# A change to a kernel

A Trainium2 kernel in raw Bass. Each change is traced through the code before it is run; then its result is given, and at the end why.

## The inputs

From the reference program:

~~~python
kernel_name = 'mk_prb_d1_jaxref_r4_0816fc'
_drawn_inputs = setup_inputs
def setup_inputs(seed: int=0):
    np.random.seed(seed)
    _w = jnp.asarray
    def _L0_attn_setup():
        import jax, jax.numpy as jnp
        import numpy as np
        B, L, DM = (2, 256, 512)
        DIN, N, DTR, K = (512, 16, 128, 4)
        key = jax.random.key(seed)
        ks = jax.random.split(key, 8)
        s = lambda k, sh: jax.random.normal(k, sh, jnp.float32) * 0.02
        A = jnp.tile(jnp.arange(1, N + 1, dtype=jnp.float32)[None, :], (DIN, 1))
        return {'x': jax.random.normal(ks[0], (B, L, DM), jnp.float32), 'W_in': s(ks[1], (DM, 2 * DIN)), 'conv_w': s(ks[2], (DIN, DIN, K)), 'conv_b': jnp.zeros((DIN,), jnp.float32), 'W_x': s(ks[3], (DIN, DTR + 2 * N)), 'W_dt': s(ks[4], (DTR, DIN)), 'b_dt': jnp.zeros((DIN,), jnp.float32), 'A_log': jnp.log(A), 'D': jnp.ones((DIN,), jnp.float32), 'W_out': s(ks[5], (DIN, DM))}
    _L0_attn_in = _L0_attn_setup()
    def _L0_ffn_setup():
        import jax, jax.numpy as jnp
        import numpy as np
        E = 8
        TOP_K = 2
        D = 512
        M = 1792
        B, S = (2, 512)
        key = jax.random.key(seed)
        kx, kg, k1, k2, k3 = jax.random.split(key, 5)
        x = jax.random.normal(kx, (B, S, D), dtype=jnp.float32)
        gate_w = jax.random.normal(kg, (D, E), dtype=jnp.float32) / np.sqrt(D)
        w1 = jax.random.normal(k1, (E, D, M), dtype=jnp.float32) / np.sqrt(D)
        w2 = jax.random.normal(k2, (E, M, D), dtype=jnp.float32) / np.sqrt(M)
        w3 = jax.random.normal(k3, (E, D, M), dtype=jnp.float32) / np.sqrt(D)
        return {'x': x, 'gate_w': gate_w, 'w1': w1, 'w2': w2, 'w3': w3}
    _L0_ffn_in = _L0_ffn_setup()
    _d = {'L0_attn_x': _L0_attn_in['x'], 'L0_attn_W_in': _L0_attn_in['W_in'], 'L0_attn_conv_w': _L0_attn_in['conv_w'], 'L0_attn_conv_b': _L0_attn_in['conv_b'], 'L0_attn_W_x': _L0_attn_in['W_x'], 'L0_attn_W_dt': _L0_attn_in['W_dt'], 'L0_attn_b_dt': _L0_attn_in['b_dt'], 'L0_attn_A_log': _L0_attn_in['A_log'], 'L0_attn_D': _L0_attn_in['D'], 'L0_attn_W_out': _L0_attn_in['W_out'], 'L0_ffn_gate_w': _L0_ffn_in['gate_w'], 'L0_ffn_w1': _L0_ffn_in['w1'], 'L0_ffn_w2': _L0_ffn_in['w2'], 'L0_ffn_w3': _L0_ffn_in['w3']}
    _x0 = _d['L0_attn_x']
    _d['L0_attn_x'] = jax.random.normal(jax.random.fold_in(jax.random.key(seed), 1), (4, 1024, 512), dtype=_x0.dtype)
    del _x0
    return _d
def setup_inputs(seed=0):
    import zlib
    import numpy as np
    out = dict(_drawn_inputs(seed))
    spreads = {'L0_attn_conv_b': (0.0, 0.1), 'L0_attn_b_dt': (0.0, 2.0), 'L0_attn_D': (1.0, 0.6)}
    factors = {'L0_attn_W_x': 8.0, 'L0_attn_W_dt': 8.0, 'L0_attn_A_log': 41.875}
    for name, (base, spread) in spreads.items():
        noise = np.random.default_rng([zlib.crc32(name.encode()), seed]).standard_normal(out[name].shape)
        drawn = base * np.exp(spread * noise) if base else spread * noise
        out[name] = jnp.asarray(drawn.astype(out[name].dtype))
    for name, factor in factors.items():
        out[name] = (out[name] * factor).astype(out[name].dtype)
    return out
~~~

## The kernel

This version passes the check below. Parts that the changes do not touch are left out, as marked.

~~~python
from contextlib import ExitStack
import concourse.bass as bass
from concourse import mybir
F32 = mybir.dt.float32
I32 = mybir.dt.int32
U32 = mybir.dt.uint32
ACT = mybir.ActivationFunctionType
ALU = mybir.AluOpType
AX = mybir.AxisListType
ds = bass.ds
P = 128
BATCH, SEQ, DM = 4, 1024, 512
TOKENS = BATCH * SEQ
DC = DM // P
DIN, NST, DTR, KC = 512, 16, 128, 4
CC = DIN // P
NX = DTR + 2 * NST
HALF = 512
NH = SEQ // HALF
E, TOP = 8, 2
MH = 1792
TT = TOKENS // P
TPB = SEQ // P
SLOTS = 256
SH = SLOTS // P
SHIFT = 8
NT = (TOKENS * TOP - E) // SLOTS + E + 1
IDW = NT * SH
NF = MH // P // 2
HM = NF * P
PAIRS = CC // 2
ROWS = BATCH * PAIRS
GROUP = 9
PLAIN = 2 * NT - ROWS * GROUP
NK = ROWS * GROUP + PLAIN
assert PLAIN > 0 and 2 * (GROUP - 1) == NST
EPS = 1e-5
LOG_MAX = 80.0
def dram(nc, name, shape, dt=F32):
    return nc.dram_tensor(name, shape, dt, kind="Internal").ap()
def bcast(ap, shape):
    return ap.broadcast_to(shape)
def norm_and_route_logits(nc, t, d):
    GT = 4
    NG = TT // GT
    with ExitStack() as ctx:
        sb = lambda n, s, dt=F32: ctx.enter_context(nc.sbuf_tensor(n, s, dt))
        sem = lambda n: ctx.enter_context(nc.semaphore(n))
# ... lines 49 to 57 left out
        ptr = [ctx.enter_context(nc.psum_tensor(f"ptr{i}", [P, HALF], F32)) for i in range(4)]
# ... lines 59 to 74 left out
        def _(eng):
            for i in range(2):
                eng.dma_start(xin[i][:, :, :], x_v[i]).then_inc(x_in[i], 16)
            eng.dma_start(t.gate[:, :, :], d["gate_w"].rearrange("(c p) e -> p c e", p=P)).then_inc(t.gate_in, 16)
            eng.dma_start(t.conv_b[:, :], d["conv_b"]).then_inc(t.small_in, 16)
            eng.dma_start(t.b_dt[:, :], d["b_dt"]).then_inc(t.small_in, 16)
            eng.dma_start(t.D[:, :], d["D"]).then_inc(t.small_in, 16)
            eng.dma_start(t.A_log[:, :, :], d["A_log"].rearrange("(c p) n -> p c n", p=P)).then_inc(t.small_in, 16)
            eng.dma_start(t.W_in[:, :, :], d["W_in"].rearrange("(c p) n -> p c n", p=P)).then_inc(t.w_in, 16)
            with eng.Fori(0, NG // 2 - 1) as g:
                for i in range(2):
                    eng.wait_ge(xn_ready, (g * 2 + i + 1) * GT)
                    eng.dma_start(xin[i][:, :, :], x_v[ds(g * 2 + i + 2, 1)].rearrange("o p t c -> (o p) t c")).then_inc(x_in[i], 16)
            eng.dma_start(t.conv_w[:, :, :, :], d["conv_w"].rearrange("k (c p) o -> p k c o", p=P)).then_inc(t.w_in, 16)
            eng.dma_start(t.W_x[:, :, :], d["W_x"].rearrange("(c p) n -> p c n", p=P)).then_inc(t.w_in, 16)
            eng.dma_start(t.W_dt[:, :], d["W_dt"]).then_inc(t.w_in, 16)
        @block.vector
        def _(eng):
            def group(g, i):
# ... lines 94 to 102 left out
                eng.wait_ge(ln_step, base + GT + 1)
                eng.tensor_scalar(ve[:, :], mv[:, :, 1], EPS, None, ALU.add).then_inc(var_ready, 1)
                eng.wait_ge(std_ready, g * 2 + i + 1)
                eng.reciprocal(r0[:, :], sd[:, :]).then_inc(ln_step, 1)
# ... lines 107 to 124 left out
        def _(eng):
            eng.memset(t.ident[:, :], 0.0).then_inc(consts, 1)
            eng.memset(t.tri[:, :], 1.0).then_inc(consts, 1)
            eng.memset(t.ones[:, :], 1.0).then_inc(consts, 1)
            eng.wait_ge(consts, 3)
            eng.affine_select(out=t.ident[:, :], in_=t.ident[:, :], compare_op=ALU.not_equal, fill=1.0,
                              base=0, pattern=[[-1, P]], channel_multiplier=1).then_inc(t.const_ready, 1)
            eng.affine_select(out=t.tri[:, :], in_=t.tri[:, :], compare_op=ALU.is_gt, fill=0.0,
                              base=0, pattern=[[1, P]], channel_multiplier=-1).then_inc(t.const_ready, 1)
            eng.iota(t.tok_id[:, :], pattern=[[P, TT]], base=0, channel_multiplier=1).then_inc(t.const_ready, 1)
            eng.iota(t.num_i[:, :], pattern=[[1, NK + 1]], base=0, channel_multiplier=0).then_inc(t.const_ready, 1)
            eng.memset(t.zero_ids[:, :], 0).then_inc(t.const_ready, 1)
            eng.memset(t.xcT[:, :, 0:KC - 1], 0.0).then_inc(t.const_ready, 1)
            eng.memset(zero_row[:, :], 0.0).then_inc(t.const_ready, 1)
            eng.wait_ge(t.const_ready, 7)
            eng.dma_start(d["ids"].rearrange("(p w) o -> p (w o)", p=P), t.zero_ids[:, :]).then_inc(t.ids_zeroed, 16)
            for tile in range(TOKENS * TOP // SLOTS, NT):
                eng.dma_start(d["ys"][tile:tile + 1, :, :, :].rearrange("o (s p) h n -> (o p) s (h n)", p=P),
                              bcast(zero_row[:, :].unsqueeze(1), [P, SH, 2 * DM])).then_inc(ys_filled, 16)
            eng.wait_ge(ys_filled, (NT - TOKENS * TOP // SLOTS) * 16)
        @block.scalar
        def _(eng):
            def group(g, i):
                eng.wait_ge(var_ready, g * 2 + i + 1)
                eng.activation(sd[:, :], ve[:, :], ACT.Sqrt).then_inc(std_ready, 1)
                eng.wait_ge(xn_ready, (g * 2 + i + 1) * GT)
                eng.dma_start(xn_v[ds(g * 2 + i, 1)].rearrange("o p t c -> (o p) t c"), xno[i][:, :, :]).then_inc(xn_stored[i], 16)
                for c in range(DC):
                    eng.wait_ge(tr_ready, (g * 2 + i) * 4 + c + 1 + 8)
                    eng.activation(t.xnT[:, c, ds((g * 2 + i) * HALF, HALF)], ptr[c][:, :], ACT.Copy).then_inc(tr_copied, 1)
            with eng.Fori(0, NG // 2) as g:
                for i in range(2):
                    group(g, i)
            for i in range(2):
                eng.wait_ge(xn_stored[i], NG * 8 + 16)
        @block.tensor
        def _(eng):
            for i in range(2):
                eng.sem_inc(xn_stored[i], 16)
            eng.sem_inc(tr_ready, 8)
            eng.sem_inc(tr_copied, 4)
            eng.wait_ge(t.const_ready, 6)
            eng.wait_ge(t.gate_in, 16)
            def group(g, i):
                eng.wait_ge(xn_ready, (g * 2 + i + 1) * GT)
                for c in range(DC):
                    eng.wait_ge(tr_copied, (g * 2 + i) * 4 + c + 1)
                    for k in range(GT):
                        last = eng.transpose(ptr[c][:, k * P:(k + 1) * P], xno[i][:, k, c * P:(c + 1) * P], t.ident[:, :])
                    last.then_inc(tr_ready, 1)
            with eng.Fori(0, NG // 2) as g:
                for i in range(2):
                    group(g, i)
            eng.wait_ge(tr_copied, NG * 4 + 4)
            for i in range(TT):
                for c in range(DC):
                    last = eng.matmul(t.ps_lg[:, i * E:(i + 1) * E], t.xnT[:, c, i * P:(i + 1) * P], t.gate[:, c, :],
                                      start=(c == 0), stop=(c == DC - 1), skip_group_check=True)
            last.then_inc(t.logits_ready, 1)
def mamba_front(nc, t, d):
    JOBS = 36
    RING = 6
    XC_X = 12
    with ExitStack() as ctx:
        sb = lambda n, s, dt=F32: ctx.enter_context(nc.sbuf_tensor(n, s, dt))
        sem = lambda n: ctx.enter_context(nc.semaphore(n))
# ... lines 191 to 202 left out
        ring = [ctx.enter_context(nc.psum_tensor(f"front{i}", [P, HALF], F32)) for i in range(RING)]
        ps_rt = ctx.enter_context(nc.psum_tensor("ps_rt", [P, HALF], F32))
# ... lines 205 to 232 left out
        pieces = [(c, h) for c in range(CC) for h in range(NH)]
        def row(name, b, c, h):
            return d[name][ds(b * PAIRS + c // 2, 1), :, c % 2, h * HALF:(h + 1) * HALF].rearrange("o p n -> (o p) n")
        @block.tensor
        def _(eng):
            eng.wait_ge(r_mask, 1)
            eng.matmul(ps_rt[:, 0:TT * E], t.tri[:, :], t.mask[:, :, :].rearrange("p i e -> p (i e)"), start=True, stop=True)
            eng.matmul(ps_rt[:, TT * E:2 * TT * E], t.ones[:, :], t.mask[:, :, :].rearrange("p i e -> p (i e)"),
                       start=False, stop=True, skip_group_check=True).then_inc(r_count, 1)
            eng.wait_ge(t.w_in, 64)
            with eng.Fori(0, BATCH) as b:
# ... lines 244 to 249 left out
                def bank():
                    s, per, n = owner[(q - RING) % JOBS]
                    eng.wait_ge(s, b * per + n - (per if q < RING else 0))
                    return ring[q % RING]
                for m in range(2 * CC):
# ... lines 255 to 289 left out
        def _(eng):
            eng.wait_ge(t.a_step, 1)
            eng.activation(t.A[:, :].rearrange("p (c n) -> p c n", n=NST), t.A_log[:, :, :], ACT.Exp).then_inc(t.a_step, 1)
            eng.wait_ge(t.a_step, 2)
            eng.activation(t.A[:, :].rearrange("p (c n) -> p c n", n=NST), t.A[:, :].rearrange("p (c n) -> p c n", n=NST), ACT.Copy, scale=-1.0).then_inc(t.a_step, 1)
            eng.wait_ge(r_max, 1)
            eng.activation(t.prob[:, :, :], t.prob[:, :, :], ACT.Exp).then_inc(r_exp, 1)
            with eng.Fori(0, BATCH) as b:
                q = 0
# ... lines 299 to 325 left out
                for quad in range(0, 8, 4):
# ... lines 327 to 333 left out
                    for i in range(quad, quad + 4):
                        eng.wait_ge(abs_ready, b * 8 + i + 1)
                        eng.activation(ez[i % 4][:, :], ez[i % 4][:, :], ACT.Exp, scale=-1.0).then_inc(exp_ready, 1)
                    for i in range(quad, quad + 4):
                        eng.wait_ge(exp_ready, b * 8 + i + 1)
# ... lines 339 to 342 left out
        def _(eng):
# ... lines 344 to 352 left out
            eng.wait_ge(t.small_in, 64)
            eng.tensor_scalar(t.A_log[:, :, :], t.A_log[:, :, :], LOG_MAX, None, ALU.min).then_inc(t.a_step, 1)
            step = [0]
            def link(ins):
                step[0] += 1
                ins.then_inc(r_step, 1)
                eng.wait_ge(r_step, step[0])
# ... lines 360 to 493 left out
        def _(eng):
            with eng.Fori(0, BATCH) as b:
                for i, (m, h) in enumerate(pieces):
                    eng.wait_ge(sr_ready, b * 8 + i + 3)
                    eng.dma_start(row("sr", b, m, h), srp[i % 2][:, :]).then_inc(sr_out[i % 2], 16)
                for i, (m, h) in enumerate(pieces):
                    eng.wait_ge(xs_ready, b * 8 + i + 1)
                    eng.dma_start(row("xs", b, m, h), xsp[i % 2][:, :]).then_inc(xs_out[i % 2], 16)
                    if i >= 1:
                        eng.wait_ge(ud_ready, b * 8 + i)
                        eng.dma_start(row("ud", b, *pieces[i - 1]), udp[(i - 1) % 2][:, :]).then_inc(ud_out[(i - 1) % 2], 16)
                eng.wait_ge(ud_ready, b * 8 + 8)
                eng.dma_start(row("ud", b, *pieces[7]), udp[1][:, :]).then_inc(ud_out[1], 16)
                eng.wait_ge(act_freed, b * XC_X + XC_X)
                for r in range(PAIRS):
                    for s in range(2):
                        eng.dma_start(d["bc"][ds((b * PAIRS + r) * NST, NST), s, :],
                                      bcT[s * NST:(s + 1) * NST, :]).then_inc(bc_out, 16)
                for i, (m, h) in enumerate(pieces):
                    eng.wait_ge(delta_ready, b * 8 + i + 1 + 4)
                    eng.dma_start(row("delta", b, m, h), dlp[i % 4][:, :]).then_inc(delta_out[i % 4], 16)
                    eng.wait_ge(du_ready, b * 8 + i + 5)
                    eng.dma_start(row("du", b, m, h), dup[i % 4][:, :]).then_inc(du_out[i % 4], 16)
            eng.dma_start(d["bc"][ROWS * NST:ROWS * NST + 2, 0, :], bcT[0:2, :]).then_inc(bc_out, 16)
            eng.dma_start(d["bc"][ROWS * NST:ROWS * NST + 2, 1, :], bcT[2:4, :]).then_inc(bc_out, 16)
            for out in (sr_out, xs_out, ud_out, delta_out, du_out):
                for o in out:
                    eng.wait_ge(o, BATCH * 8 * 16 // len(out) + 16)
            eng.wait_ge(bc_out, BATCH * 64 + 96)
        @block.gpsimd
        def _(eng):
            eng.wait_ge(slots_ready, 1)
            eng.wait_ge(t.ids_zeroed, 16)
            n = 0
            for k in range(TOP):
                for i in range(TT):
                    eng.indirect_dma_start(out=d["ids"], out_offset=bass.IndirectOffsetOnAxis(ap=t.place[:, k, i:i + 1], axis=0),
                                           in_=t.tok_id[:, i:i + 1], in_offset=None).then_inc(t.ids_written, 16)
                    n += 16
            eng.wait_ge(t.ids_written, n)
            eng.dma_start(t.ids[:, :], d["ids"].rearrange("(p w) o -> p (w o)", p=P)).then_inc(t.ids_loaded, 16)
            eng.wait_ge(t.ids_loaded, 16)
def experts_and_scan(nc, t, d):
    LAG = 3
    TURN = 5
    HR = 4
    RING3 = [0, 1, 2, 0, 1, 2, 1]
    RING4 = [f % HR for f in range(NF)]
    CHUNK = 3 * DM
    AHEAD = 3
    F32R = mybir.dt.float32r
    SCAN = [("p", 0, 0), ("p", 1, 0), ("s", 0, 0), ("s", 0, 1), ("s", 1, 0), ("q", 0, 0), ("s", 1, 1), ("r", 0, 0),
            ("q", 1, 0), ("r", 1, 0)]
    NS = len(SCAN)
    STEPS = [2, 1, 2, 1, 2, 1, 1]
    assert sum(STEPS) == NS and len(STEPS) == NF
    done = {key: n + 1 for n, key in enumerate(SCAN)}
    with ExitStack() as ctx:
        sb = lambda n, s, dt=F32: ctx.enter_context(nc.sbuf_tensor(n, s, dt))
        sem = lambda n: ctx.enter_context(nc.semaphore(n))
        ps = lambda n: ctx.enter_context(nc.psum_tensor(n, [P, HALF], F32))
        raw = [sb(f"w_raw{i}", [P, CHUNK]) for i in range(3)]
        whi = [sb(f"w_hi{f}", [P, CHUNK], F32R) for f in range(NF)]
        wlo = [sb(f"w_lo{f}", [P, CHUNK], F32R) for f in range(NF)]
        delta = sb("delta_b", [P, 2, SEQ])
        du = sb("du_b", [P, 2, SEQ])
        y = sb("y_b", [P, 2, SEQ])
        dA = [sb(f"dA{i}", [P, 2, SEQ]) for i in range(2)]
        hs = [sb(f"h_states{i}", [P, 2, SEQ]) for i in range(2)]
        bc = [sb(f"bc{i}", [P, 2, SEQ]) for i in range(2)]
        xg = sb("xg", [P, SH, DM])
        xhi = sb("x_hi", [P, DC, SLOTS], F32R)
        xlo = sb("x_lo", [P, DC, SLOTS], F32R)
        hid = [sb(f"hidden{i}", [P, SLOTS]) for i in range(3)]
        hhi = [sb(f"h_hi{i}", [P, SLOTS], F32R) for i in range(HR)]
        hlo = [sb(f"h_lo{i}", [P, SLOTS], F32R) for i in range(HR)]
        og = sb("og", [P, SH, DM])
        idc = sb("ids_now", [P, SH], U32)
        ph = [ps(f"ph{i}") for i in range(HR)]
        po = [ps(f"po{i}") for i in range(SH)]
        px = [ps(f"px{i}") for i in range(2)]
        raw_in = [sem(f"raw_in{f}") for f in range(NF)]
        whi_done = sem("whi_done")
        w_ready = sem("w_ready")
        xg_in = sem("xg_in")
        xg_turned = sem("xg_turned")
        xhi_ready = sem("xhi_ready")
        xT_ready = sem("xT_ready")
        up_done = sem("up_done")
        tanh_done = sem("tanh_done")
        gate_step = sem("gate_step")
        val_done = sem("val_done")
        hhi_done = sem("hhi_done")
        hid_done = sem("hid_done")
        down_done = sem("down_done")
        out_copied = sem("out_copied")
        ys_out = sem("ys_out")
        ids_now = sem("ids_now_ready")
        row_in = sem("row_in")
        sr_in = sem("sr_in")
        bc_in = [sem(f"bc_in{i}") for i in range(2)]
        dA_ready = sem("dA_ready")
        scan_step = sem("scan_step")
        y_final = sem("y_final")
        y_out = sem("y_out")
        act_sync = sem("act_sync")
        pool_sync = sem("pool_sync")
        block = ctx.enter_context(nc.Block())
        def before(f, ring):
            same = [g for g in range(f) if ring[g] == ring[f]]
            if same:
                return same[-1] + NF
            return max(g for g in range(NF) if ring[g] == ring[f])
        def meta(eng, what, k, most):
            return eng.value_load(t.meta[0:1, what, ds(k, 1)], min_val=0, max_val=most)
        def all_steps(eng, body, row_start=None, row_end=None):
            with eng.Fori(0, BATCH) as b:
                with eng.Fori(0, PAIRS) as r:
                    row = b * PAIRS + r
                    if row_start:
                        row_start(row)
                    with eng.Fori(0, GROUP - 1) as j:
                        body(row * GROUP + j, (row, r, j), False, False)
                    body(row * GROUP + GROUP - 1, None, row, False)
                    if row_end:
                        row_end(row)
            with eng.Fori(0, PLAIN) as j:
                live = meta(eng, 2, ROWS * GROUP + j, 1)
                with eng.If(live > 0):
                    body(ROWS * GROUP + j, None, False, True)
        @block.sync
        def _(eng):
            def chunk(e, h, f):
                dst = raw[RING3[f]]
                at = h * HM + f * P
                for n, name in enumerate(("w1", "w3")):
                    eng.dma_start(dst[:, n * DM:(n + 1) * DM].rearrange("p (k m) -> p k m", m=P),
                                  d[name][ds(e, 1), :, ds(at, P)].rearrange("o (k p) m -> (o p) k m", p=P)).then_inc(raw_in[f], 16)
                eng.dma_start(dst[:, 2 * DM:3 * DM], d["w2"][ds(e, 1), ds(at, P), :].rearrange("o p n -> (o p) n")).then_inc(raw_in[f], 16)
            def weights(k, chunks):
                again = meta(eng, 1, k, 2)
# ... lines 635 to 645 left out
            def bc_load(m, i):
                eng.dma_start(bc[i][:, :, :].rearrange("p s n -> p (s n)"),
                              bcast(d["bc"][ds(m, 1), :, :].rearrange("o s n -> o (s n)"), [P, 2 * SEQ])).then_inc(bc_in[i], 16)
            def body(k, scan, final, plain):
                weights(k, [NF - 1])
                if scan is None:
                    weights(k + 1, range(NF - 1))
                    return
                row, r, j = scan
                at = (row * (GROUP - 1) + j) * NS + NS
                for chunks, i in (((0, 1, 2), 0), ((3, 4), 1), ((5,), None)):
                    if i is not None:
                        weights(k + 1, chunks)
                        eng.wait_ge(scan_step, at + done["q", i, 0])
                        bc_load(row * NST + j * 2 + 2 + i, i)
                    else:
                        weights(k + 1, chunks)
# ... lines 663 to 670 left out
            for i in range(2):
                eng.wait_ge(bc_in[i], 16 * (ROWS * NST // 2 + 1))
        @block.gpsimd
        def _(eng):
            def gather(k):
                tile = meta(eng, 4, k, NT - 1)
                eng.tensor_copy(idc[:, :], t.ids[:, ds(tile * SH, SH)]).then_inc(ids_now, 1)
                eng.wait_ge(ids_now, k + 1)
                eng.sem_inc(pool_sync, 1)
                for s in range(SH):
                    eng.indirect_dma_start(out=xg[:, s, :], out_offset=None, in_=d["xn"],
                                           in_offset=bass.IndirectOffsetOnAxis(ap=idc[:, s:s + 1], axis=0)).then_inc(xg_in, 16)
            def body(k, scan, final, plain):
                eng.wait_ge(xg_turned, k + 1)
                eng.sem_inc(pool_sync, 1)
                eng.wait_ge(xg_in, k * 32 + 32)
                eng.sem_inc(pool_sync, 1)
                gather(k + 1)
                if plain:
                    eng.wait_ge(xg_in, k * 32 + 64)
                    eng.sem_inc(pool_sync, 1)
            def row_start(row):
                for buf, name in ((delta, "delta"), (du, "du"), (y, "ud")):
                    eng.dma_start(buf[:, :, :], d[name][ds(row, 1), :, :, :].rearrange("o p c n -> (o p) c n")).then_inc(row_in, 16)
            def row_end(row):
                eng.wait_ge(scan_step, (row + 1) * (GROUP - 1) * NS + NS)
                eng.sem_inc(pool_sync, 1)
                eng.dma_start(dA[0][:, :, :], d["sr"][ds(row, 1), :, :, :].rearrange("o p c n -> (o p) c n")).then_inc(sr_in, 16)
                eng.wait_ge(y_final, row + 2)
                eng.sem_inc(pool_sync, 1)
                eng.dma_start(d["yg"][ds(row, 1), :, :, :].rearrange("o p c n -> (o p) c n"), y[:, :, :]).then_inc(y_out, 16)
                eng.wait_ge(y_out, row * 16 + 16)
                eng.sem_inc(pool_sync, 1)
            gather(0)
            all_steps(eng, body, row_start, row_end)
            eng.wait_ge(xg_in, (ROWS * GROUP + 1) * 32)
        @block.tensor
        def _(eng):
            eng.sem_inc(down_done, NF)
            def turn(k):
                eng.wait_ge(xg_in, k * 32 + 32)
                for c in range(DC):
                    for s in range(SH):
                        last = eng.transpose(px[c // 2][:, (c % 2) * SLOTS + s * P:(c % 2) * SLOTS + (s + 1) * P],
                                             xg[:, s, c * P:(c + 1) * P], t.ident[:, :])
                last.then_inc(xg_turned, 1)
            def up_waits(k, f):
                if f == 0:
                    eng.wait_ge(xT_ready, k * 2 + 2)
                eng.wait_ge(w_ready, k * NF + f + 1 + 1)
                eng.wait_ge(val_done, k * NF + before(f, RING4) + 1)
            def up(k, f):
                up_waits(k, f)
                for n in range(2):
                    for c in range(DC):
                        at = n * DM + c * P
                        for p, (w, x) in enumerate(((whi, xhi), (whi, xlo), (wlo, xhi))):
                            last = eng.matmul(ph[RING4[f]][:, n * SLOTS:(n + 1) * SLOTS], w[f][:, at:at + P], x[:, c, :],
                                              start=(n == 0 and c == 0 and p == 0), stop=(c == DC - 1 and p == 2),
                                              skip_group_check=True)
                last.then_inc(up_done, 1)
            def down_waits(k, f):
                eng.wait_ge(hid_done, k * NF + NF + f + 1)
                if f == 0:
                    eng.wait_ge(out_copied, k * SH + SH)
            def down(k, f):
                down_waits(k, f)
                for s in range(SH):
                    for p, (h, w) in enumerate(((hhi, whi), (hhi, wlo), (hlo, whi))):
                        last = eng.matmul(po[s][:, :], h[RING4[f]][:, s * P:(s + 1) * P], w[f][:, 2 * DM:3 * DM],
                                          start=(f == 0 and p == 0), stop=(f == NF - 1 and p == 2))
                last.then_inc(down_done, 1)
            def work(k):
                for f in range(NF + LAG):
                    if f < NF:
                        up(k, f)
                    if f == TURN:
                        turn(k + 1)
                    if f >= LAG:
                        down(k, f - LAG)
            def body(k, scan, final, plain):
                if plain:
                    work(k)
                    return
                live = meta(eng, 2, k, 1)
                with eng.If(live > 0):
                    work(k)
                with eng.Else():
                    eng.drain()
                    for f in range(NF + LAG):
                        if f < NF:
                            up_waits(k, f)
                            eng.sem_inc(up_done, 1)
                        if f == TURN:
                            eng.wait_ge(xg_in, k * 32 + 64)
                            eng.sem_inc(xg_turned, 1)
                        if f >= LAG:
                            down_waits(k, f - LAG)
                            eng.sem_inc(down_done, 1)
            turn(0)
            all_steps(eng, body)
        @block.scalar
        def _(eng):
            def split(k, f, again):
                with eng.If(again > 0):
                    eng.wait_ge(raw_in[f], k * 48 + 48)
                    eng.wait_ge(down_done, k * NF + f + 1)
                    eng.activation(whi[f][:, :], raw[RING3[f]][:, :], ACT.Copy).then_inc(whi_done, 1)
                with eng.Else():
                    eng.wait_ge(raw_in[f], k * 48 + 48)
                    eng.wait_ge(whi_done, k * NF + f + 1)
                    eng.sem_inc(whi_done, 1)
            def turned(k):
                eng.wait_ge(xg_turned, k + 1)
                eng.wait_ge(up_done, k * NF + 1)
                for i in range(2):
                    eng.activation(xhi[:, 2 * i:2 * i + 2, :].rearrange("p c n -> p (c n)"), px[i][:, :],
                                   ACT.Copy).then_inc(xhi_ready, 1)
            def tanh(k, f):
                eng.wait_ge(up_done, k * NF + f + 1 + 1)
                eng.wait_ge(hid_done, k * NF + before(f, RING3) + 1)
                eng.activation(hid[RING3[f]][:, :], ph[RING4[f]][:, 0:SLOTS], ACT.Tanh, scale=0.5).then_inc(tanh_done, 1)
            def hidden_hi(k, f):
                eng.wait_ge(val_done, k * NF + NF + f + 1)
                eng.wait_ge(down_done, k * NF + before(f, RING4) + 1)
                eng.activation(hhi[RING4[f]][:, :], hid[RING3[f]][:, :], ACT.Copy).then_inc(hhi_done, 1)
            def decay(scan, i, c):
                row, r, j = scan
                at = (row * (GROUP - 1) + j) * NS
                eng.wait_ge(scan_step, at + done["s", i, c])
                if i == 0 and c == 0:
                    eng.sem_inc(act_sync, 1)
                    eng.wait_ge(row_in, row * 48 + 48)
                    eng.sem_inc(act_sync, 1)
                    eng.wait_ge(y_final, row + 1)
                eng.sem_inc(act_sync, 1)
                eng.activation(dA[i][:, c, :], delta[:, c, :], ACT.Exp,
                               scale=t.A[:, ds((r * 2 + c) * NST + j * 2 + i, 1)]).then_inc(dA_ready, 1)
            def outputs(k, plain):
                tile = meta(eng, 4, k, NT - 1)
                half = meta(eng, 3, k, 1)
                eng.wait_ge(down_done, k * NF + 2 * NF)
                eng.wait_ge(ys_out, k * 16 + 16)
                for s in range(SH):
                    eng.activation(og[:, s, :], po[s][:, :], ACT.Copy).then_inc(out_copied, 1)
                eng.wait_ge(out_copied, k * SH + 2 * SH)
                eng.dma_start(d["ys"][ds(tile, 1), :, ds(half, 1), :].rearrange("o (s p) h n -> (o p) s (h n)", p=P),
                              og[:, :, :]).then_inc(ys_out, 16)
                if plain:
                    eng.wait_ge(ys_out, k * 16 + 32)
                    eng.sem_inc(act_sync, 1)
            WHEN = {0: (0, 0), 1: (0, 1), 2: (1, 0), 3: (1, 1)}
            def body(k, scan, final, plain):
                again = meta(eng, 1, k, 2)
                then = meta(eng, 1, k + 1, 2)
                for f in range(NF):
                    tanh(k, f)
                    if f < NF - AHEAD:
                        split(k, f + AHEAD, again)
                    else:
                        split(k + 1, f - (NF - AHEAD), then)
                    if scan is not None and f in WHEN:
                        decay(scan, *WHEN[f])
                    if f == NF - 1:
                        turned(k + 1)
                    hidden_hi(k, f)
                outputs(k, plain)
            one = meta(eng, 1, 0, 2)
            for f in range(AHEAD):
                split(0, f, one)
            turned(0)
            all_steps(eng, body)
            eng.wait_ge(ys_out, ROWS * GROUP * 16 + 16)
        @block.vector
        def _(eng):
            eng.sem_inc(val_done, NF)
            eng.sem_inc(hid_done, NF)
            eng.sem_inc(scan_step, NS)
            eng.sem_inc(out_copied, SH)
            eng.sem_inc(ys_out, 16)
            eng.sem_inc(y_final, 1)
            eng.sem_inc(up_done, 1)
            eng.sem_inc(whi_done, 1)
            eng.sem_inc(w_ready, 1)
            def split(k, f, again):
                with eng.If(again > 0):
                    eng.wait_ge(whi_done, k * NF + f + 1 + 1)
                    eng.tensor_tensor(wlo[f][:, :], raw[RING3[f]][:, :], whi[f][:, :].bitcast(F32),
                                      ALU.subtract).then_inc(w_ready, 1)
                with eng.Else():
                    eng.wait_ge(whi_done, k * NF + f + 1 + 1)
                    eng.wait_ge(w_ready, k * NF + f + 1)
                    eng.sem_inc(w_ready, 1)
            def turned(k):
                for i in range(2):
                    eng.wait_ge(xhi_ready, k * 2 + i + 1)
                    eng.tensor_tensor(xlo[:, 2 * i:2 * i + 2, :].rearrange("p c n -> p (c n)"), px[i][:, :],
                                      xhi[:, 2 * i:2 * i + 2, :].rearrange("p c n -> p (c n)").bitcast(F32),
                                      ALU.subtract).then_inc(xT_ready, 1)
            def gate(k, f):
                eng.wait_ge(tanh_done, k * NF + f + 1)
                eng.scalar_tensor_tensor(out=hid[RING3[f]][:, :], in0=hid[RING3[f]][:, :], scalar=1.0,
                                         in1=ph[RING4[f]][:, 0:SLOTS], op0=ALU.add, op1=ALU.mult).then_inc(gate_step, 1)
            def value(k, f):
                eng.wait_ge(gate_step, k * NF + f + 1)
                eng.scalar_tensor_tensor(out=hid[RING3[f]][:, :], in0=hid[RING3[f]][:, :], scalar=0.5,
                                         in1=ph[RING4[f]][:, SLOTS:2 * SLOTS], op0=ALU.mult, op1=ALU.mult).then_inc(val_done, 1)
            def hidden_lo(k, f):
                eng.wait_ge(hhi_done, k * NF + f + 1)
                eng.tensor_tensor(hlo[RING4[f]][:, :], hid[RING3[f]][:, :], hhi[RING4[f]][:, :].bitcast(F32),
                                  ALU.subtract).then_inc(hid_done, 1)
            def scan_one(scan, n):
                row, r, j = scan
                kind, i, c = SCAN[n]
                m = row * (GROUP - 1) + j
                at = m * NS + NS
                need = lambda *key: eng.wait_ge(scan_step, at + done[key])
                if kind == "p":
                    if i == 0:
                        eng.wait_ge(row_in, row * 48 + 48)
                    eng.wait_ge(bc_in[i], m * 16 + 16)
                    eng.wait_ge(scan_step, at - NS + done["r", i, 0])
                    ins = eng.tensor_tensor(hs[i][:, :, :], du[:, :, :], bcast(bc[i][:, 0:1, :], [P, 2, SEQ]), ALU.mult)
                elif kind == "s":
                    need("p", i, 0)
                    eng.wait_ge(dA_ready, m * 4 + i * 2 + c + 1)
                    ins = eng.tensor_tensor_scan(hs[i][:, c, :], dA[i][:, c, :], hs[i][:, c, :], 0.0, ALU.mult, ALU.add)
                elif kind == "q":
                    need("s", i, 1)
                    ins = eng.tensor_tensor(hs[i][:, :, :], hs[i][:, :, :], bcast(bc[i][:, 1:2, :], [P, 2, SEQ]), ALU.mult)
                else:
                    need("q", i, 0)
                    ins = eng.tensor_tensor(y[:, :, :], y[:, :, :], hs[i][:, :, :], ALU.add)
                ins.then_inc(scan_step, 1)
            def body(k, scan, final, plain):
                again = meta(eng, 1, k, 2)
                then = meta(eng, 1, k + 1, 2)
                n = 0
                for f in range(NF):
                    gate(k, f)
                    if f > 0:
                        hidden_lo(k, f - 1)
                    value(k, f)
                    if f == NF - 1:
                        turned(k + 1)
                        hidden_lo(k, f)
                    if f < NF - AHEAD:
                        split(k, f + AHEAD, again)
                    else:
                        split(k + 1, f - (NF - AHEAD), then)
                    if scan is not None:
                        for _ in range(STEPS[f]):
                            scan_one(scan, n)
                            n += 1
                    if final is not False and f == NF - 2:
                        eng.wait_ge(sr_in, final * 16 + 16)
                        flat = lambda v: v[:, :, :].rearrange("p c n -> p (c n)")
                        eng.scalar_tensor_tensor(out=flat(y), in0=flat(y), scalar=0.5, in1=flat(dA[0]),
                                                 op0=ALU.mult, op1=ALU.mult).then_inc(y_final, 1)
            one = meta(eng, 1, 0, 2)
            for f in range(AHEAD):
                split(0, f, one)
            turned(0)
            all_steps(eng, body)
def mamba_out_and_combine(nc, t, d):
    with ExitStack() as ctx:
        sb = lambda n, s, dt=F32: ctx.enter_context(nc.sbuf_tensor(n, s, dt))
        sem = lambda n: ctx.enter_context(nc.semaphore(n))
        NB = 4
# ... lines 940 to 948 left out
        pz = [ctx.enter_context(nc.psum_tensor(f"pz{i}", [P, DM], F32)) for i in range(NB)]
# ... lines 950 to 959 left out
        ROUNDS = TT // NB
        @block.sync
        def _(eng):
            eng.dma_start(wo[:, :, :], d["W_out"].rearrange("(c p) n -> p c n", p=P)).then_inc(wo_in, 16)
            with eng.Fori(0, BATCH) as b:
                for k in range(TPB):
                    i = k % NB
                    tile = b * TPB + k
                    eng.wait_ge(summed, tile + 1)
                    for buf, name in ((yg, "yg"), (xs, "xs")):
                        for r in range(PAIRS):
                            eng.dma_start(buf[i][:, 2 * r:2 * r + 2, :], d[name][ds(b * PAIRS + r, 1), :, :, k * P:(k + 1) * P].rearrange(
                                "o p c n -> (o p) c n")).then_inc(mm_in[i], 16)
                    eng.dma_start(xr[i][:, :], d["x"][ds(tile * P, P), :]).then_inc(mm_in[i], 16)
        @block.gpsimd
        def _(eng):
            with eng.Fori(0, ROUNDS) as r:
                for i in range(NB):
                    tile = r * NB + i
                    eng.wait_ge(summed, tile + 1)
                    eng.sem_inc(pool_sync, 1)
                    eng.tensor_copy(sl[i][:, :], t.slot[:, :, ds(tile, 1)].rearrange("p k o -> p (k o)")).then_inc(now, 1)
                    eng.tensor_copy(wg[i][:, :], t.wgt[:, :, ds(tile, 1)].rearrange("p k o -> p (k o)")).then_inc(now, 1)
                    eng.wait_ge(now, tile * 2 + 2)
                    eng.sem_inc(pool_sync, 1)
                    for k, buf in enumerate((e1, e2)):
                        eng.indirect_dma_start(out=buf[i][:, :], out_offset=None, in_=d["ys"].rearrange("t s h n -> (t s) (h n)"),
                                               in_offset=bass.IndirectOffsetOnAxis(ap=sl[i][:, k:k + 1], axis=0)).then_inc(e_in[i], 16)
        @block.tensor
        def _(eng):
            eng.sem_inc(summed, NB)
            for i in range(NB):
                eng.sem_inc(out_st[i], 16)
            eng.wait_ge(wo_in, 16)
            with eng.Fori(0, ROUNDS) as r:
                for i in range(NB):
                    eng.wait_ge(mm_in[i], r * 80 + 80)
                    eng.wait_ge(summed, r * NB + i + 1)
                    for c in range(CC):
                        eng.matmul(pz[i][:, :], yg[i][:, c, :], wo[:, c, :], start=(c == 0), stop=False, skip_group_check=True)
                    for c in range(CC):
                        last = eng.matmul(pz[i][:, c * P:(c + 1) * P], xs[i][:, c, :], t.ident[:, :], start=False,
                                          stop=(c == CC - 1), skip_group_check=True)
                    last.then_inc(proj, 1)
        @block.vector
        def _(eng):
            with eng.Fori(0, ROUNDS) as r:
                for i in range(NB):
                    tile = r * NB + i
                    eng.wait_ge(proj, tile + 1)
                    eng.wait_ge(mm_in[i], r * 80 + 80)
                    eng.wait_ge(out_st[i], r * 16 + 16)
                    eng.tensor_tensor(acc[i][:, :], xr[i][:, :], pz[i][:, :], ALU.add).then_inc(sum_step, 1)
                    eng.wait_ge(e_in[i], r * 32 + 32)
                    eng.wait_ge(now, tile * 2 + 2)
                    for n in range(4):
                        eng.wait_ge(sum_step, tile * 4 + n + 1)
                        ins = eng.scalar_tensor_tensor(out=acc[i][:, :], in0=(e1, e2)[n // 2][i][:, (n % 2) * DM:(n % 2 + 1) * DM],
                                                       scalar=wg[i][:, n // 2:n // 2 + 1], in1=acc[i][:, :],
                                                       op0=ALU.mult, op1=ALU.add)
                        ins.then_inc(sum_step if n < 3 else summed, 1)
        @block.scalar
        def _(eng):
            with eng.Fori(0, ROUNDS) as r:
                for i in range(NB):
                    tile = r * NB + i
                    eng.wait_ge(summed, tile + 1 + NB)
                    eng.dma_start(d["out"][ds(tile * P, P), :], acc[i][:, :]).then_inc(out_st[i], 16)
            for i in range(NB):
                eng.wait_ge(out_st[i], ROUNDS * 16 + 16)
class Shared:
    pass
def build(nc, d):
    d["xn"] = dram(nc, "xn_d", [TOKENS, DM])
    for name in ("sr", "xs", "ud", "delta", "du", "yg"):
        d[name] = dram(nc, f"{name}_d", [ROWS, P, 2, SEQ])
    d["bc"] = dram(nc, "bc_d", [ROWS * NST + 2, 2, SEQ])
    d["ids"] = dram(nc, "ids_d", [P * IDW, 1], U32)
    d["ys"] = dram(nc, "ys_d", [NT, SLOTS, 2, DM])
    with ExitStack() as ctx:
        sem = lambda n: ctx.enter_context(nc.semaphore(n))
        sb = lambda n, s, dt=F32: ctx.enter_context(nc.sbuf_tensor(n, s, dt))
        t = Shared()
        t.ident = sb("ident", [P, P])
        t.ones = sb("ones", [P, P])
        t.A = sb("A", [P, CC * NST])
# ... lines 1046 to 1058 left out
        with ExitStack() as front:
            fsb = lambda n, s, dt=F32: front.enter_context(nc.sbuf_tensor(n, s, dt))
# ... lines 1061 to 1092 left out
            t.ps_lg = front.enter_context(nc.psum_tensor("ps_lg", [P, HALF], F32))
# ... lines 1094 to 1097 left out
def kernel(**inputs):
# ... lines 1099 to 1119 left out
    for name, a in lay.items():
        a = np.ascontiguousarray(a)
        arrays[f"in_{name}"] = a
        d[name] = nc.dram_tensor(f"in_{name}", a.shape, mybir.dt.from_np(a.dtype), kind="ExternalInput").ap()
    d["out"] = nc.dram_tensor("out_0", (TOKENS, DM), F32, kind="ExternalOutput").ap()
# ... lines 1125 to 1128 left out
~~~

## The check

Each version is built for the chip and then run in the instruction-level simulator with its race detector on. The run must end, and the outputs must be finite and agree with the reference within bounds. A version can fail by a data race, a semaphore race, a deadlock, NaN or inf, wrong values, a read of memory that it has not written, or a refusal by the build. The simulator fills memory that was never written with NaN and refuses most reads of bytes that still belong to an earlier tile.

## Change 1, to the kernel above

~~~diff
--- before.py
+++ after.py
@@ -535,17 +535,19 @@
             eng.wait_ge(t.ids_loaded, 16)
 def experts_and_scan(nc, t, d):
     LAG = 3
-    TURN = 5
+    ORDER = [("up", 3), ("down", 0), ("up", 4), ("down", 1), ("turn", 0), ("up", 5), ("down", 2), ("up", 6), ("down", 3),
+             ("down", 4), ("down", 5), ("next up", 0), ("next up", 1), ("down", 6), ("next up", 2)]
+    assert sorted(f for what, f in ORDER if what == "down") == list(range(NF)) and LAG == 3
     HR = 4
     RING3 = [0, 1, 2, 0, 1, 2, 1]
     RING4 = [f % HR for f in range(NF)]
     CHUNK = 3 * DM
     AHEAD = 3
     F32R = mybir.dt.float32r
-    SCAN = [("p", 0, 0), ("p", 1, 0), ("s", 0, 0), ("s", 0, 1), ("s", 1, 0), ("q", 0, 0), ("s", 1, 1), ("r", 0, 0),
+    SCAN = [("p", 0, 0), ("s", 0, 0), ("s", 0, 1), ("p", 1, 0), ("q", 0, 0), ("s", 1, 0), ("r", 0, 0), ("s", 1, 1),
             ("q", 1, 0), ("r", 1, 0)]
     NS = len(SCAN)
-    STEPS = [2, 1, 2, 1, 2, 1, 1]
+    STEPS = [1, 2, 1, 2, 2, 1, 1]
     assert sum(STEPS) == NS and len(STEPS) == NF
     done = {key: n + 1 for n, key in enumerate(SCAN)}
     with ExitStack() as ctx:
@@ -569,6 +571,7 @@
         hlo = [sb(f"h_lo{i}", [P, SLOTS], F32R) for i in range(HR)]
         og = sb("og", [P, SH, DM])
         idc = sb("ids_now", [P, SH], U32)
+        warm = sb("table_warm", [P, 1])
         ph = [ps(f"ph{i}") for i in range(HR)]
         po = [ps(f"po{i}") for i in range(SH)]
         px = [ps(f"px{i}") for i in range(2)]
@@ -590,6 +593,7 @@
         ys_out = sem("ys_out")
         ids_now = sem("ids_now_ready")
         row_in = sem("row_in")
+        y_in = sem("y_in")
         sr_in = sem("sr_in")
         bc_in = [sem(f"bc_in{i}") for i in range(2)]
         dA_ready = sem("dA_ready")
@@ -606,12 +610,10 @@
             return max(g for g in range(NF) if ring[g] == ring[f])
         def meta(eng, what, k, most):
             return eng.value_load(t.meta[0:1, what, ds(k, 1)], min_val=0, max_val=most)
-        def all_steps(eng, body, row_start=None, row_end=None):
+        def all_steps(eng, body, row_end=None):
             with eng.Fori(0, BATCH) as b:
                 with eng.Fori(0, PAIRS) as r:
                     row = b * PAIRS + r
-                    if row_start:
-                        row_start(row)
                     with eng.Fori(0, GROUP - 1) as j:
                         body(row * GROUP + j, (row, r, j), False, False)
                     body(row * GROUP + GROUP - 1, None, row, False)
@@ -689,20 +691,27 @@
                 if plain:
                     eng.wait_ge(xg_in, k * 32 + 64)
                     eng.sem_inc(pool_sync, 1)
-            def row_start(row):
-                for buf, name in ((delta, "delta"), (du, "du"), (y, "ud")):
-                    eng.dma_start(buf[:, :, :], d[name][ds(row, 1), :, :, :].rearrange("o p c n -> (o p) c n")).then_inc(row_in, 16)
+            def load(buf, name, row):
+                return eng.dma_start(buf[:, :, :], d[name][ds(row, 1), :, :, :].rearrange("o p c n -> (o p) c n"))
             def row_end(row):
                 eng.wait_ge(scan_step, (row + 1) * (GROUP - 1) * NS + NS)
                 eng.sem_inc(pool_sync, 1)
-                eng.dma_start(dA[0][:, :, :], d["sr"][ds(row, 1), :, :, :].rearrange("o p c n -> (o p) c n")).then_inc(sr_in, 16)
+                load(dA[0], "sr", row).then_inc(sr_in, 16)
+                with eng.If(row < ROWS - 1):
+                    load(delta, "delta", row + 1).then_inc(row_in, 16)
+                    load(du, "du", row + 1).then_inc(row_in, 16)
                 eng.wait_ge(y_final, row + 2)
                 eng.sem_inc(pool_sync, 1)
                 eng.dma_start(d["yg"][ds(row, 1), :, :, :].rearrange("o p c n -> (o p) c n"), y[:, :, :]).then_inc(y_out, 16)
                 eng.wait_ge(y_out, row * 16 + 16)
                 eng.sem_inc(pool_sync, 1)
+                with eng.If(row < ROWS - 1):
+                    load(y, "ud", row + 1).then_inc(y_in, 16)
+            load(delta, "delta", 0).then_inc(row_in, 16)
+            load(du, "du", 0).then_inc(row_in, 16)
+            load(y, "ud", 0).then_inc(y_in, 16)
             gather(0)
-            all_steps(eng, body, row_start, row_end)
+            all_steps(eng, body, row_end)
             eng.wait_ge(xg_in, (ROWS * GROUP + 1) * 32)
         @block.tensor
         def _(eng):
@@ -741,13 +750,15 @@
                                           start=(f == 0 and p == 0), stop=(f == NF - 1 and p == 2))
                 last.then_inc(down_done, 1)
             def work(k):
-                for f in range(NF + LAG):
-                    if f < NF:
+                for what, f in ORDER:
+                    if what == "up":
                         up(k, f)
-                    if f == TURN:
+                    elif what == "next up":
+                        up(k + 1, f)
+                    elif what == "down":
+                        down(k, f)
+                    else:
                         turn(k + 1)
-                    if f >= LAG:
-                        down(k, f - LAG)
             def body(k, scan, final, plain):
                 if plain:
                     work(k)
@@ -757,17 +768,19 @@
                     work(k)
                 with eng.Else():
                     eng.drain()
-                    for f in range(NF + LAG):
-                        if f < NF:
-                            up_waits(k, f)
-                            eng.sem_inc(up_done, 1)
-                        if f == TURN:
+                    for what, f in ORDER:
+                        if what == "turn":
                             eng.wait_ge(xg_in, k * 32 + 64)
                             eng.sem_inc(xg_turned, 1)
-                        if f >= LAG:
-                            down_waits(k, f - LAG)
+                        elif what == "down":
+                            down_waits(k, f)
                             eng.sem_inc(down_done, 1)
+                        else:
+                            up_waits(k if what == "up" else k + 1, f)
+                            eng.sem_inc(up_done, 1)
             turn(0)
+            for f in range(LAG):
+                up(0, f)
             all_steps(eng, body)
         @block.scalar
         def _(eng):
@@ -800,7 +813,7 @@
                 eng.wait_ge(scan_step, at + done["s", i, c])
                 if i == 0 and c == 0:
                     eng.sem_inc(act_sync, 1)
-                    eng.wait_ge(row_in, row * 48 + 48)
+                    eng.wait_ge(row_in, row * 32 + 32)
                     eng.sem_inc(act_sync, 1)
                     eng.wait_ge(y_final, row + 1)
                 eng.sem_inc(act_sync, 1)
@@ -819,26 +832,38 @@
                 if plain:
                     eng.wait_ge(ys_out, k * 16 + 32)
                     eng.sem_inc(act_sync, 1)
-            WHEN = {0: (0, 0), 1: (0, 1), 2: (1, 0), 3: (1, 1)}
+            WHEN = {1: ((0, 0),), 2: ((0, 1),), 3: ((1, 0),), 4: ((1, 1),)}
+            def one_chunk(k, f, again, then):
+                if f == NF - 1:
+                    turned(k + 1)
+                tanh(k, f)
+                if f < NF - AHEAD:
+                    split(k, f + AHEAD, again)
+                else:
+                    split(k + 1, f - (NF - AHEAD), then)
             def body(k, scan, final, plain):
                 again = meta(eng, 1, k, 2)
                 then = meta(eng, 1, k + 1, 2)
-                for f in range(NF):
-                    tanh(k, f)
-                    if f < NF - AHEAD:
-                        split(k, f + AHEAD, again)
+                for f in range(1, NF + 1):
+                    if f < NF:
+                        one_chunk(k, f, again, then)
                     else:
-                        split(k + 1, f - (NF - AHEAD), then)
+                        one_chunk(k + 1, 0, then, None)
                     if scan is not None and f in WHEN:
-                        decay(scan, *WHEN[f])
-                    if f == NF - 1:
-                        turned(k + 1)
-                    hidden_hi(k, f)
+                        for i, c in WHEN[f]:
+                            decay(scan, i, c)
+                    if f < NF:
+                        hidden_hi(k, f)
+                    else:
+                        hidden_hi(k + 1, 0)
                 outputs(k, plain)
+            eng.activation(warm[:, :], t.A[:, 0:1], ACT.Exp)
             one = meta(eng, 1, 0, 2)
             for f in range(AHEAD):
                 split(0, f, one)
             turned(0)
+            one_chunk(0, 0, one, None)
+            hidden_hi(0, 0)
             all_steps(eng, body)
             eng.wait_ge(ys_out, ROWS * GROUP * 16 + 16)
         @block.vector
@@ -887,7 +912,7 @@
                 need = lambda *key: eng.wait_ge(scan_step, at + done[key])
                 if kind == "p":
                     if i == 0:
-                        eng.wait_ge(row_in, row * 48 + 48)
+                        eng.wait_ge(row_in, row * 32 + 32)
                     eng.wait_ge(bc_in[i], m * 16 + 16)
                     eng.wait_ge(scan_step, at - NS + done["r", i, 0])
                     ins = eng.tensor_tensor(hs[i][:, :, :], du[:, :, :], bcast(bc[i][:, 0:1, :], [P, 2, SEQ]), ALU.mult)
@@ -899,6 +924,8 @@
                     need("s", i, 1)
                     ins = eng.tensor_tensor(hs[i][:, :, :], hs[i][:, :, :], bcast(bc[i][:, 1:2, :], [P, 2, SEQ]), ALU.mult)
                 else:
+                    if i == 0:
+                        eng.wait_ge(y_in, row * 16 + 16)
                     need("q", i, 0)
                     ins = eng.tensor_tensor(y[:, :, :], y[:, :, :], hs[i][:, :, :], ALU.add)
                 ins.then_inc(scan_step, 1)
@@ -907,12 +934,14 @@
                 then = meta(eng, 1, k + 1, 2)
                 n = 0
                 for f in range(NF):
+                    if f == NF - 1:
+                        hidden_lo(k, f - 1)
+                        turned(k + 1)
                     gate(k, f)
-                    if f > 0:
+                    if 0 < f < NF - 1:
                         hidden_lo(k, f - 1)
                     value(k, f)
                     if f == NF - 1:
-                        turned(k + 1)
                         hidden_lo(k, f)
                     if f < NF - AHEAD:
                         split(k, f + AHEAD, again)
@@ -922,7 +951,7 @@
                         for _ in range(STEPS[f]):
                             scan_one(scan, n)
                             n += 1
-                    if final is not False and f == NF - 2:
+                    if final is not False and f == NF - 3:
                         eng.wait_ge(sr_in, final * 16 + 16)
                         flat = lambda v: v[:, :, :].rearrange("p c n -> p (c n)")
                         eng.scalar_tensor_tensor(out=flat(y), in0=flat(y), scalar=0.5, in1=flat(dA[0]),
@@ -1032,7 +1061,7 @@
 def build(nc, d):
     d["xn"] = dram(nc, "xn_d", [TOKENS, DM])
     for name in ("sr", "xs", "ud", "delta", "du", "yg"):
-        d[name] = dram(nc, f"{name}_d", [ROWS, P, 2, SEQ])
+        d[name] = dram(nc, f"{name}_d", [ROWS + 1, P, 2, SEQ])
     d["bc"] = dram(nc, "bc_d", [ROWS * NST + 2, 2, SEQ])
     d["ids"] = dram(nc, "ids_d", [P * IDW, 1], U32)
     d["ys"] = dram(nc, "ys_d", [NT, SLOTS, 2, DM])
~~~

### Trace

1. The hunks, in the diff's order.
- `TURN` goes and `ORDER` comes, so PE issues ups 0 to 2 one step early. `SCAN` and `STEPS` are permuted.
- `warm` [P,1] in SBUF and semaphore `y_in` are added. `row_start` leaves `all_steps`.
- gpsimd: `load` now runs in the prologue and in `row_end`. `row_in` counts 32 per row and y has its own count.
- PE: `work`, the dead branch and the prologue follow `ORDER`, with `up(0, f)` for f 0 to 2 ahead of the loop.
- ACT: `WHEN` shifts by one. `one_chunk` is new, and `body` runs f = 1..7, where 7 stands for (k+1, 0). The prologue gains the warm Exp, `one_chunk(0, 0, ...)` and `hidden_hi(0, 0)`.
- DVE: row waits change, `turned` moves before `gate(k, 6)`, and the final multiply moves to f = 4.
- Six DRAM tensors get ROWS + 1 rows.

2. Constants. `NT` = 8184 // 256 + 9 = 31 + 9 = 40. There are 8 `ROWS`, so 72 steps are grouped and `PLAIN` = 80 - 72 = 8. Plain steps run only under `with eng.If(live > 0)`, and a skipped one increments nothing.

3. Does an early up overwrite a `ph` bank still being read? `up(k+1, 0)` writes ph[0]. It waits for val_done (k+1)*7 + before(0) + 1 with before(0) = 4. With the initial 7, that is `value(k, 4)`, the last reader of ph[0] in step k. Ups 1 and 2 likewise wait for `value(k, 5)` and `value(k, 6)`. In the prologue, the targets 5, 6 and 7 are met by the initial 7. The banks are ordered.

4. Do early ups see the right operands? `up(k+1, 0)` waits for xT_ready (k+1)*2 + 2, that is `turned(k+1)`. That waits for up_done (k+1)*7 + 1, which with the initial 1 means all seven ups of step k, so xhi is free. `w_ready` at (k+1)*7 + f + 2 names the split of that chunk, and the split of whi[f] waited for `down(k, f)`. `turn(k+1)` overwrites px only after `up(k, 0)` waited for xT_ready, so the DVE reads of px for step k are over. Closed.

5. Row buffers. The delta and du loads for row + 1 come after scan_step (row+1)*80 + 10, that is every scan of the row. Those scans waited for `dA_ready`, so ACT's delta reads are over as well. `y` is loaded after `y_out`. Readers wait for row_in row*32 + 32 and y_in row*16 + 16, and at most one row's loads are outstanding on each. The last row is guarded by `row < ROWS - 1`. `sr` overwrites dA[0] after all scans, and the next decay into it waits for y_final row + 1. Closed.

6. Scan order. DVE runs p0 | s00 s01 | p1 | q0 s10 | r0 s11 | q1 | r1 over f = 0..6. ACT gives decays (0,0) to (1,1) at f = 1..4. At f = 1, s01 needs ACT's f = 2 decay. On the way ACT needs `value(k, 1)`, which DVE issues before its scans at f = 1, plus `up(k, 2)` and `split(k, 5)`, neither of which needs a later DVE trip. At f = 3, s10 needs ACT's f = 3 decay, which comes before `hidden_hi(k, 3)`. At f = 4, s11 has its decay at ACT's f = 4, after `split(k+1, 0)`. No cycle shows there. The slot waits inside `weights` are partly left out and stay untested.

7. The warm Exp reads t.A and writes `warm`, which nothing reads. An SBUF source and destination are legal on ACT. It closes.

8. The shifted tail of ACT against DVE. At f = 7, `body(k)` on ACT runs `one_chunk(k + 1, 0, then, None)`, then `hidden_hi(k + 1, 0)`, and only after it `outputs(k, plain)`. `hidden_hi` begins `eng.wait_ge(val_done, k * NF + NF + f + 1)`; called with k + 1 and f = 0, that is (k+1)*7 + 8. Who supplies it?
 - `val_done` gets 7 from `eng.sem_inc(val_done, NF)` and one per `value(k, f)` on DVE.
 - DVE's loop still reads `for f in range(NF)` with `gate(k, f)` and `value(k, f)`, so after finishing step k it stands at 7 + 7*(k+1) = (k+1)*7 + 7. That is one short of the target.
 - The missing increment is `value(k+1, 0)`, in DVE's next body.

9. First trip: ACT's prologue `hidden_hi(0, 0)` needs 8. DVE starts body 0, and `gate(0, 0)` has its tanh from ACT's `one_chunk(0, 0, ...)`, which needs the PE prologue's `up(0, 0)`. `value(0, 0)` then makes 8 and ACT goes on. A middle trip, k = 30: ACT needs 31*7 + 8 = 225. DVE reaches 7 + 217 = 224 at the end of body 30, and its body 31 adds the next at f = 0. Before that it needs no `outputs(30)`: `gate(31, 0)` wants tanh(31, 0), which ACT issued first. The middle closes.

10. Last trip: what follows the last executed body on DVE? Its block ends with `turned(0)` and `all_steps(eng, body)`, and the diff adds no gate or value after that. Suppose all eight plain steps are live: the last k is 79. ACT waits for val_done 80*7 + 8 = 568. DVE has given 7 + 560 = 567 and its stream ends. If a plain step is dead, every engine skips it and the last live k takes this role. If none is live, k = 71 does, with ACT waiting for 512 against 511. Could another line raise val_done? Its increments are only the initial 7 and `value`. The question ends at the hang.

11. Consequences: `outputs(k)` sits behind that wait on the ACT queue, which the Trainium skill gives as strict FIFO, so the last step's `og` store is never issued. The ACT stream never ends. tanh(k+1, 0) before it is met, because PE issues `next up` 0 and DVE did the splits and `turned(k+1)`. So ACT does reach the `hidden_hi` wait and stays there.

12. Dead grouped steps: the else branch walks `ORDER` with the same waits and increments after `eng.drain()`, so counts match. If a dead step preceded a live one, the early ups would be missing, but the plain skip already relies on dead steps coming last.

13. Weighing. Banks, xhi, row buffers and scan order are closed by named waits, and no race is found before the end. The stuck wait holds on every schedule: ACT was rotated by one chunk and PE by three, while DVE has no matching epilogue for chunk 0 of the step after the last. The forecast is a run whose ScalarE waits for ever on `val_done` in the last executed step.

Verdict before the run: it deadlocks (chance of passing: 4 in 100).

### Result

The version deadlocked.

~~~text
DeadlockException: Deadlock detected!
simulate(): machine quiescent with 5 timeline(s) still parked — deadlock:
  The program has branches, so an instruction said to be still to come may never run.
  Core 0: ACT is stuck at I-6159 (RegisterAlu, just before kernel.py:809): val_done (Sem174) is 511 and must be >= 512. DVE I-7256 (TensorScalarPtr, kernel.py:901) would have added 1, but DVE has gone past it and it hasn't run.
  Core 0: PL is stuck at I-7462 (EventSemaphore): barrier_Pool_Activation_PE_DVE_SP_gather (Sem96) is 3 and must be >= 4. ACT I-7453 (Drain) would add 1, but comes 158 instructions after I-6159, where ACT is stuck; 4 more instructions would add to it.
  Core 0: DVE is stuck at I-7458 (EventSemaphore): barrier_Pool_Activation_PE_DVE_SP_release (Sem97) is 0 and must be >= 1. PL I-7463 (EventSemaphore) would add 4, but comes 1 instruction after I-7462, where PL is stuck; 1 more instruction would add to it.
  Core 0: PE is stuck at I-7456 (EventSemaphore): barrier_Pool_Activation_PE_DVE_SP_release (Sem97) is 0 and must be >= 1. PL I-7463 (EventSemaphore) would add 4, but comes 1 instruction after I-7462, where PL is stuck; 1 more instruction would add to it.
  Core 0: SP is stuck at I-7460 (EventSemaphore, just before kernel.py:992): barrier_Pool_Activation_PE_DVE_SP_release (Sem97) is 0 and must be >= 1. PL I-7463 (EventSemaphore) would add 4, but comes 1 instruction after I-7462, where PL is stuck; 1 more instruction would add to it.
~~~

## Trying a fix

Steps 8 to 10 found this fault. The message's 511 and 512 are step 10's numbers for k = 71: ACT sits in `hidden_hi(k + 1, 0)`, DVE's stream has no `value(72, 0)`. The other four engines only wait at the closing barrier.

~~~diff
--- before.py
+++ after.py
@@ -845,4 +845,5 @@
                 again = meta(eng, 1, k, 2)
                 then = meta(eng, 1, k + 1, 2)
+                hidden_hi(k, 0)
                 for f in range(1, NF + 1):
                     if f < NF:
@@ -855,6 +856,4 @@
                     if f < NF:
                         hidden_hi(k, f)
-                    else:
-                        hidden_hi(k + 1, 0)
                 outputs(k, plain)
             eng.activation(warm[:, :], t.A[:, 0:1], ACT.Exp)
@@ -864,5 +863,4 @@
             turned(0)
             one_chunk(0, 0, one, None)
-            hidden_hi(0, 0)
             all_steps(eng, body)
             eng.wait_ge(ys_out, ROWS * GROUP * 16 + 16)
~~~

Each `hidden_hi(k, 0)` now sits in body k, where DVE issues `value(k, 0)` first; after k = 71 ACT only needs `tanh(72, 0)` and `split(72, 3)`, which it already passed. `outputs(k)` now precedes `hidden_hi(k + 1, 0)` and needs only downs of step k and the earlier store, so no cycle appears. Early ups and rotated tanh stay. The remaining risk is a race or wrong value that the hang hid, such as leftover chunk loads behind left-out lines. Chance of passing: 84 in 100.

The patched version passed the check.

The run confirms that the hang is gone and that no race or wrong value stood behind it; the patched version was not run on a chip. The patch cures the fault and gives up `hidden_hi(k + 1, 0)` ahead of `outputs(k)`. DVE does have a `value` for k = 72, but under `with eng.If(live > 0)`, skipped here. `outputs` also waits for its own copies, `out_copied`. A matching DVE epilogue, untried, would be another place.

## Why change 1 failed

The rule comes from the code and the message: the count that a wait asks for must be reached by increments that have run or still will run. Before the change `hidden_hi(k, f)` ran with f = 0 to 6 inside body k, so DVE's body of the same step met each target. A chip would hang too, since the wait is in the program; the Trainium skill's hang page lists unsatisfiable semaphore waits as a kernel-level cause.

The trace in hindsight. The forecast was right, by the real cause: step 8 found the wait one short and step 10 gave the numbers. Steps 3, 4, 5, 9 and 11 were recounted and hold. The result settles step 10's open choice: no plain step was live in this run, so the case with all eight live was not run. Step 6 left the slot waits inside `weights` untested, and step 12 assumed without printed lines that dead steps come last. The patched version keeps the new scan order, `ORDER` and row loads, so the simulator raises no fault in what steps 3 to 6 examined.

To carry over. When one engine's loop is rotated so that its tail works on the next step, count for the last executed trip whether the increments already made, its own included, and those that the other engines will still make reach the target of each wait in that tail.
